# A change to a kernel

A Trainium2 kernel in Tile for eight cores. Each change is traced through the code before it is run; then its result is given, and at the end why.

## The reference

~~~python
import numpy as np
import jax
import jax.numpy as jnp
def _softmax(x, axis=-1):
    return jax.nn.softmax(x, axis=axis)
def _gelu(x):
    return jax.nn.gelu(x, approximate=True)
def _silu(x):
    return jax.nn.silu(x)
def _sigmoid(x):
    return jax.nn.sigmoid(x)
def _layernorm(x, axis=-1, eps=1e-05):
    m = jnp.mean(x, axis=axis, keepdims=True)
    v = jnp.var(x, axis=axis, keepdims=True)
    return (x - m) / jnp.sqrt(v + eps)
def _scatter_add(tgt, idx, src, axis=0):
    return tgt.at[idx].add(src)
def _segment_sum(src, seg, n):
    return jax.ops.segment_sum(src, seg, n)
kernel_name = 'mk_pixart_resid_d1_seqx_r8_b65e8d'
def setup_float32(seed: int=0):
    np.random.seed(seed)
    _w = jnp.asarray
    def _rec_inputs():
        import jax
        import jax.numpy as jnp
        _rk = jax.random.key(0)
        x = 7.22e-05 + 1 * jax.random.normal(jax.random.fold_in(_rk, 1), (4, 512, 128), jnp.float32)
        _lenS = 512 - jax.random.randint(jax.random.fold_in(_rk, 7), (4,), 0, max(1, 512 // 4) + 1, jnp.int32)
        _lenS2 = 77 - jax.random.randint(jax.random.fold_in(_rk, 8), (4,), 0, max(1, 77 // 4) + 1, jnp.int32)
        _ctx_1024P = jax.random.normal(jax.random.fold_in(_rk, 11), (4, 16, 128), jnp.float32)
        _ctx_1024c = jax.random.dirichlet(jax.random.fold_in(_rk, 511), 0.3 * jnp.ones((16,), jnp.float32), (4, 77))
        _ctx_1024t = jnp.einsum('bsk,bkd->bsd', _ctx_1024c, _ctx_1024P)
        _ctx_1024t = _ctx_1024t * jax.lax.rsqrt(jnp.mean(jnp.square(_ctx_1024t)) + 1e-12) * 0.953939
        ctx_1024 = 4.13588e-05 + 0.999923 * (_ctx_1024t + 0.3 * jax.random.normal(jax.random.fold_in(_rk, 611), (4, 77, 128), jnp.float32))
        condB_tau = jax.random.uniform(jax.random.fold_in(_rk, 12), (4,), jnp.float32, 0.0, 1.45372)
        fside_BxS2_0 = 0.0088954 + 1.00633 * jax.random.normal(jax.random.fold_in(_rk, 13), (4, 77), jnp.float32)
        return (x, ctx_1024, condB_tau, fside_BxS2_0)
    x, ctx_1024, condB_tau, fside_BxS2_0 = _rec_inputs()
    def _L0_xcond_setup():
        import jax, jax.numpy as jnp
        import numpy as np
        D_MODEL = 128
        N_HEADS = 16
        key = jax.random.key(0)
        ks = jax.random.split(key, 16)
        B, L, S, D = (4, 256, 256, D_MODEL)
        inp = {'q': jax.random.normal(ks[0], (B, L, D), jnp.float32), 'k': jax.random.normal(ks[1], (B, S, D), jnp.float32), 'v': jax.random.normal(ks[2], (B, S, D), jnp.float32), 'tau': jax.random.uniform(ks[3], (B, 1), jnp.float32, 0.5, 1.5), 'delta': jax.random.normal(ks[4], (B, S), jnp.float32)}
        s = 1.0 / np.sqrt(D)
        inp['Wq'] = jax.random.normal(ks[5], (D, D), jnp.float32) * s
        inp['bq'] = jnp.zeros((D,), jnp.float32)
        inp['Wk'] = jax.random.normal(ks[6], (D, D), jnp.float32) * s
        inp['bk'] = jnp.zeros((D,), jnp.float32)
        inp['Wv'] = jax.random.normal(ks[7], (D, D), jnp.float32) * s
        inp['bv'] = jnp.zeros((D,), jnp.float32)
        inp['Wo'] = jax.random.normal(ks[8], (D, D), jnp.float32) * s
        inp['bo'] = jnp.zeros((D,), jnp.float32)
        return inp
    _L0_xcond_all = _L0_xcond_setup()
    _L0_xcond_in = {k: v for k, v in _L0_xcond_all.items() if k in ('Wq', 'bq', 'Wk', 'bk', 'Wv', 'bv', 'Wo', 'bo')}
    del _L0_xcond_all
    def _L0_ffn_setup():
        import jax, jax.numpy as jnp
        import numpy as np
        N_HEADS = 4
        key = jax.random.key(0)
        k1, k2, k3, k4 = jax.random.split(key, 4)
        dmodel, n_experts, expert_size = (128, 64, 128)
        B, S = (4, 256)
        x = jax.random.normal(k1, (B, S, dmodel), dtype=jnp.float32)
        expert_sel = jax.random.normal(k2, (n_experts, dmodel), dtype=jnp.float32) * dmodel ** (-0.5)
        keys = jax.random.normal(k3, (n_experts, dmodel, expert_size), dtype=jnp.float32) * dmodel ** (-0.5)
        values = jax.random.normal(k4, (n_experts, expert_size, dmodel), dtype=jnp.float32) * (n_experts * expert_size) ** (-0.5)
        return {'x': x, 'expert_sel': expert_sel, 'keys': keys, 'values': values}
    _L0_ffn_all = _L0_ffn_setup()
    _L0_ffn_in = {k: v for k, v in _L0_ffn_all.items() if k in ('expert_sel', 'keys', 'values')}
    del _L0_ffn_all
    return {'x': x, 'ctx_1024': ctx_1024, 'condB_tau': condB_tau, 'fside_BxS2_0': fside_BxS2_0, 'L0_xcond_Wq': _L0_xcond_in['Wq'], 'L0_xcond_bq': _L0_xcond_in['bq'], 'L0_xcond_Wk': _L0_xcond_in['Wk'], 'L0_xcond_bk': _L0_xcond_in['bk'], 'L0_xcond_Wv': _L0_xcond_in['Wv'], 'L0_xcond_bv': _L0_xcond_in['bv'], 'L0_xcond_Wo': _L0_xcond_in['Wo'], 'L0_xcond_bo': _L0_xcond_in['bo'], 'L0_ffn_expert_sel': _L0_ffn_in['expert_sel'], 'L0_ffn_keys': _L0_ffn_in['keys'], 'L0_ffn_values': _L0_ffn_in['values']}
def reference_float32(x, ctx_1024, condB_tau, fside_BxS2_0, L0_xcond_Wq, L0_xcond_bq, L0_xcond_Wk, L0_xcond_bk, L0_xcond_Wv, L0_xcond_bv, L0_xcond_Wo, L0_xcond_bo, L0_ffn_expert_sel, L0_ffn_keys, L0_ffn_values):
    import jax
    import jax.numpy as jnp
    def _L0_xcond_ref(q, k, v, tau, delta, Wq, bq, Wk, bk, Wv, bv, Wo, bo):
        import jax, jax.numpy as jnp
        import numpy as np
        D_MODEL = 128
        N_HEADS = 16
        B, L, D = q.shape
        S = k.shape[1]
        H = N_HEADS
        E = D // H
        qh = (q @ Wq.T + bq).reshape(B, L, H, E)
        kh = (k @ Wk.T + bk).reshape(B, S, H, E)
        vh = (v @ Wv.T + bv).reshape(B, S, H, E)
        scale = 1.0 / np.sqrt(E).astype(np.float32)
        scores = jnp.einsum('blhe,bshe->bhls', qh, kh)
        scores = scores * tau[:, None, None, :] + delta[:, None, None, :]
        a = jax.nn.softmax(scale * scores, axis=-1)
        out = jnp.einsum('bhls,bshd->blhd', a, vh).reshape(B, L, D)
        return out @ Wo.T + bo
    def _L0_ffn_ref(x, expert_sel, keys, values):
        import jax, jax.numpy as jnp
        import numpy as np
        N_HEADS = 4
        B, S, d = x.shape
        n_experts = keys.shape[0]
        xf = x.reshape(-1, d)
        N = xf.shape[0]
        logits = xf @ expert_sel.T
        sel = jax.nn.sigmoid(logits)
        sel_val, sel_idx = jax.lax.top_k(sel, N_HEADS)
        gates = jnp.zeros((N, n_experts), dtype=x.dtype)
        gates = gates.at[jnp.arange(N)[:, None], sel_idx].set(sel_val)
        h = jnp.einsum('nd,kde->nke', xf, keys)
        scores = jax.nn.relu(h) * gates[:, :, None]
        out = jnp.einsum('nke,kev->nv', scores, values)
        return out.reshape(B, S, -1)
    x = x + _L0_xcond_ref(_layernorm(x, axis=-1), ctx_1024, ctx_1024, condB_tau[:, None], fside_BxS2_0, L0_xcond_Wq, L0_xcond_bq, L0_xcond_Wk, L0_xcond_bk, L0_xcond_Wv, L0_xcond_bv, L0_xcond_Wo, L0_xcond_bo)
    x = x + _L0_ffn_ref(_layernorm(x, axis=-1), L0_ffn_expert_sel, L0_ffn_keys, L0_ffn_values)
    return x
_drawn_inputs = setup_float32
def setup_float32(seed=0):
    import zlib
    import numpy as np
    out = dict(_drawn_inputs(seed))
    spreads = {'L0_xcond_bq': (0.0, 0.283),
     'L0_xcond_bk': (0.0, 0.8),
     'L0_xcond_bv': (0.0, 0.1),
     'L0_xcond_bo': (0.0, 0.1)}
    factors = {}
    for name, (base, spread) in spreads.items():
        noise = np.random.default_rng([zlib.crc32(name.encode()), seed]).standard_normal(out[name].shape)
        drawn = base * np.exp(spread * noise) if base else spread * noise
        out[name] = jnp.asarray(drawn.astype(out[name].dtype))
    for name, factor in factors.items():
        out[name] = (out[name] * factor).astype(out[name].dtype)
    return out
def setup_inputs():
    return {k: jnp.asarray(v).astype(jnp.bfloat16) for k, v in setup_float32(0).items()}
def reference(**inputs):
    out = reference_float32(**{k: v.astype(jnp.float32) for k, v in inputs.items()})
    return jax.tree.map(lambda v: v.astype(jnp.bfloat16), out)
~~~

## The kernel

This version passes the check below. Parts that the changes do not touch are left out, as marked.

~~~python
import math
import re
from contextlib import ExitStack
import concourse.tile as tile
from concourse import mybir, bass
from concourse.libnrt import PhysicalAddress, get_dma_mask_from_physical, logical_to_physical_core_id
BF = mybir.dt.bfloat16
F32 = mybir.dt.float32
ACT = mybir.ActivationFunctionType
OP = mybir.AluOpType
AX = mybir.AxisListType
BATCH = ("core_a", "core_b")
CORES = ("core_a", "core_b", "hbm")
NQ = 16
H0 = [0, 1, 3, 4, 5]
CR = [128, 128, 128, 128, 104]
# ... lines 17 to 36 stand in the diff
        "x": (BATCH, "hbm", None),
        "ctx_1024": (BATCH, None, None),
        "condB_tau": (BATCH,),
        "fside_BxS2_0": (BATCH, None),
        "L0_ffn_keys": (CORES, None, None),
        "L0_ffn_values": (CORES, None, None),
    }
class Op:
    def __init__(self, name, eng, fn, deps, lat, take, free, part, bank):
        self.name, self.eng, self.fn, self.lat, self.take, self.free, self.part, self.bank = name, eng, fn, lat, take, free, part, bank
        self.deps = [d for d in deps if d is not None]
def kernel(tc, ins, outs):
    nc = tc.nc
    out = outs[0]
    V, A, P, PL = nc.vector, nc.scalar, nc.tensor, nc.gpsimd
    ops = []
    def add(name, eng, dur, fn, deps=(), lat=None, take=None, free=None, part=None, ps=None):
        if isinstance(eng, dict):
            g = fn
        else:
            eng = {eng: dur}
            g = (lambda on: fn()) if fn else None
        bank = [b for b in [free if any(e != "NONE" for e in eng) else None, *(ps if isinstance(ps, list) else [ps])] if b]
        op = Op(name, eng, g, deps, lat, take, free, part, bank)
        op.index = len(ops)
        ops.append(op)
        return op
    with tc.sbuf_pool(name="sb", bufs=1) as sb, tc.psum_pool(name="psum", bufs=1) as psum, ExitStack() as stack:
        T = {}
# ... lines 66 to 68 left out
        acc = psum.tile([128, 512], F32, name="acc")
# ... lines 70 to 72 left out
        def sbank(name, dt=F32):
            k = SLOT[0]
            p = sm[k % 3][:, (k // 3) * 256:(k // 3 + 1) * 256]
            T[name] = p if dt == F32 else p.bitcast(dt)
            return T[name]
        def row(ap):
            return ap.rearrange("(a b) -> a b", a=1)
        xs = sb.tile([128, 2, 128], BF, name="xs")
# ... lines 81 to 83 left out
        bor = sb.tile([1, 256], BF, name="bor")
        boc = sb.tile([128, 1], BF, name="boc")
        colt = sb.tile([64, 1], F32, name="colt")
        colk = sb.tile([64, 2], F32, name="colk")
        colq = sb.tile([64, 2], F32, name="colq")
        colv = sb.tile([128, 1], F32, name="colv")
        colo = sb.tile([128, 1], F32, name="colo")
# ... lines 91 to 95 left out
        ident = sb.tile([128, 128], BF, name="ident")
        cmat = sb.tile([128, 128], BF, name="cmat")
        psel = sb.tile([64, 2, 2, 8, 4], BF, name="psel")
        eps = sb.tile([128, 1], F32, name="eps")
        ones = sb.tile([128, 128], BF, name="ones")
        warm = sb.tile([128, 256], BF, name="warm")
        mask8 = sb.tile([64, 8], BF, name="mask8")
        hm = sb.tile([128, 5, 3], BF, name="hm")
        ctxF = sb.tile([128, 640], BF, name="ctxF")
        mask = sb.tile([64, 8, 77], BF, name="mask")
        VA = sb.tile([128, 2, 5, 3, 9], BF, name="VA")
        QA = sb.tile([73, 2, 2, 128], BF, name="QA")
        NM = sb.tile([128, 2, 2, 73], BF, name="NM")
# ... lines 109 to 116 stand in the diff
        woC = sb.tile([128, 128], BF, name="woC")
        selT = sb.tile([128, 128], BF, name="selT")
        xnT = [sb.tile([128, 128], BF, name=f"xnT{j}") for j in range(2)]
        kb = [sb.tile([64, 77], BF, name=f"kb{g}") for g in range(2)]
        xcT = [sb.tile([128, 128], BF, name=f"xcT{j}") for j in range(2)]
        grow = [sb.tile([1, 64 * 128], BF, name=f"grow{j}") for j in range(2)]
        R = [[sb.tile([128, 512], BF, name=f"R{j}_{q}") for q in range(NQ)] for j in range(2)]
        osb = [sb.tile([128, 128], BF, name=f"osb{j}") for j in range(2)]
        def evac(name, dst, src, deps, n=128, bias=None, **kw):
            def f(on):
                d, s_ = dst(), src()
                if on == "ACT":
                    A.copy(d, s_) if bias is None else A.activation(d, s_, ACT.Identity, bias=bias)
                elif bias is None:
                    V.tensor_copy(d, s_)
                else:
                    V.tensor_scalar(d, s_, bias, None, OP.add)
            ta, td = 0.052 + n / 1200, n / 960
            if bias is not None:
                ta, td = ta + 0.09, td + 0.06
            return add(name, {"ACT": ta, "DVE": td}, None, f, deps, **kw)
        def ld(name, dst, src, dur=0.01, eng="SP", issue=0.38):
            e = {"SP": nc.sync, "POOL": PL}[eng]
            o = add("i_" + name, eng, issue if eng == "SP" else 0.57, lambda: e.dma_start(out=dst, in_=src), lat=1.0)
            return add("l_" + name, "DMAQ", dur, None, [o])
        def transp(name, src, deps, n=128, m=128):
            def f():
                p = sbank(name, BF)
                P.transpose(p[0:m, 0:n], src, ident[0:n, 0:n])
            return add(name, "PE", 0.066, f, deps + [c_id], take="s")
        def f():
            PL.memset(eps[:], 1e-5)
            PL.memset(ident[:], 0.0)
# ... lines 150 to 157 stand in the diff
        l_bk = ld("bk", colk[:], ins["L0_xcond_bk"][:].rearrange("(g p) -> p g", g=2), eng="POOL")
        l_tau = ld("tau", colt[:], ins["condB_tau"][:].partition_broadcast(64), eng="POOL")
        l_bq = ld("bq", colq[:], ins["L0_xcond_bq"][:].rearrange("(g p) -> p g", g=2), eng="POOL")
        l_dl = ld("dl", KA[72:73, 0:1232].rearrange("a (h s) -> a h s", s=77),
                  ins["fside_BxS2_0"][:].unsqueeze(1).to_broadcast([1, 16, 77]), issue=0.55)
        def ldw(name, dst, src, h):
            return ld(name, dst[:], ins[src][h * 4:h * 4 + 4].rearrange("k d e -> d k e"), 0.728)
        l_mk = [ldw("mk0", mk[0], "L0_ffn_keys", 0)]
        l_wv = ld("wv", wraw["v"][:], ins["L0_xcond_Wv"][:], 0.182)
        l_wo = ld("wo", wraw["o"][:], ins["L0_xcond_Wo"][:], 0.182)
        l_mk.append(ldw("mk1", mk[1], "L0_ffn_keys", 1))
        l_mv = [ldw("mv0", mvl[0], "L0_ffn_values", 0)]
        l_sel = ld("sel", sel[:], ins["L0_ffn_expert_sel"][:], 0.1, issue=0.55)
        l_bv = ld("bv", colv[:], ins["L0_xcond_bv"][:].rearrange("(p a) -> p a", a=1), eng="POOL")
        l_boc = ld("boc", boc[:], ins["L0_xcond_bo"][:].rearrange("(p a) -> p a", a=1))
        l_bor = ld("bor", bor[:].rearrange("a (r d) -> a r d", r=2), row(ins["L0_xcond_bo"][:]).unsqueeze(1).to_broadcast([1, 2, 128]), issue=0.55)
        l_mv.append(ldw("mv1", mvl[1], "L0_ffn_values", 1))
        c_gath = add("c_gath", "DVE", 1.08, lambda: V.memset(gath[:], 0.0))
        c_ones = add("c_ones", "POOL", 0.14, lambda: PL.memset(ones[:], 1.0))
        def f():
            with nc.allow_low_precision("a sum of zeros and one one"):
                V.tensor_reduce(mask8[:], ident[0:64, 0:64].rearrange("p (h i) -> p h i", i=8), AX.X, OP.add)
        c_m8 = add("c_m8", "DVE", 0.15, f, [c_id])
        c_qa = add("c_qa", "DVE", 0.35, lambda: V.tensor_copy(
            QA[64:73, :, :, :].rearrange("r j g t -> r (j g t)"), ident[64:73, 72:73].to_broadcast([9, 512])), [c_id])
# ... lines 183 to 190 stand in the diff
            T["cc"] = stack.enter_context(cm)
        w_in = add("w_in", "POOL", 1.0, f, [c_gath], lat=0.0)
        c_hot = []
        for g in range(2):
            def f(on, g=g):
                e = {"POOL": PL.tensor_copy, "DVE": V.tensor_copy, "ACT": A.copy}[on]
                e(KA[64:72, g * 616:(g + 1) * 616].rearrange("r (h s) -> r h s", s=77),
                  ident[64:72, 64:72].unsqueeze(2).to_broadcast([8, 8, 77]))
            c_hot.append(add(f"c_hot{g}", {"POOL": 0.68, "DVE": 0.42, "ACT": 0.65}, None, f, [c_id]))
        def f():
            PL.memset(NM[:], 0.0)
            PL.memset(NM[:, :, :, 72:73], 1.0)
        c_nm = add("c_nm", "POOL", 0.45, f)
        def f():
            PL.memset(hm[:], 1.0)
            for c in range(5):
                o_ = 128 * c - 77 * H0[c]
                PL.affine_select(out=hm[:, c, :], in_=hm[:, c, :], pattern=[[-77, 3]], compare_op=OP.is_ge, fill=0.0,
                                 base=o_, channel_multiplier=1)
                PL.affine_select(out=hm[:, c, :], in_=hm[:, c, :], pattern=[[77, 3]], compare_op=OP.is_ge, fill=0.0,
                                 base=76 - o_, channel_multiplier=-1)
        c_hm = add("c_hm", "POOL", 2.0, f)
        def f():
            for g in range(2):
                PL.tensor_copy(VA[:, g, :, :, 8:9], hm[:].unsqueeze(3))
        c_va = add("c_va", "POOL", 0.35, f, [c_hm])
        def f():
            perm = ident[0:64, 0:64].rearrange("k (r h i) -> k h r i", r=8, h=2)
            PL.tensor_copy(psel[:, 0, :, :, :], perm)
            PL.tensor_scalar(psel[:, 1, :, :, :], perm, -1.0, None, OP.mult)
        c_ps = add("c_ps", "POOL", 0.35, f, [c_id])
        def bc(i, dst, src):
            cc = T["cc"]
            n = cc.remote_dma_broadcast_einops(dst[:], src[:], remote_sem=cc.sems[i], repeat="R p k f -> S p R k f")
            cc.wait_inc(cc.sems[i], n, acquire=[dst[:]])
        w_rdy, o = [], None
        for i, (dst_, src_, l) in enumerate([(kch[0], mk[0], l_mk[0]), (kch[1], mk[1], l_mk[1]), (vch[0], mvl[0], l_mv[0]),
                                             (vch[1], mvl[1], l_mv[1])]):
            o = add(f"i_w{i}", "POOL", 0.06, lambda i=i, dst_=dst_, src_=src_: bc(i, dst_, src_), [l, w_in, l_bv, o], lat=0.37)
            w_rdy.append(add(f"w{i}", "DMAQ", 2.913, None, [o], lat=0.9))
        w_k, w_v = w_rdy[0:2], w_rdy[2:4]
        o = transp("tctx", ctx[:], [l_ctx], n=77)
        o_ctxT = evac("ctxT", lambda: ctxT[:], lambda: T["tctx"][:, 0:77], [o], n=77, free=o)
        o = transp("twk", wraw["k"][:], [l_wk])
        o_wkT = evac("wkT", lambda: wT["k"][:], lambda: T["twk"][:, 0:128], [o], free=o)
        o_ka = []
        for g in range(2):
            def f(g=g):
# ... lines 239 to 245 stand in the diff
        o = transp("twq", wraw["q"][:], [l_wq])
        o_wq = evac("wqT", lambda: wT["q"][:], lambda: T["twq"][:, 0:128], [o], free=o)
        def f(on):
            (A.copy if on == "ACT" else V.tensor_copy)(
                ctxF[:, 0:616].rearrange("d (h s) -> d h s", s=77), ctxT[:].unsqueeze(1).to_broadcast([128, 8, 77]))
        o_ctxF = add("ctxF", {"ACT": 0.62, "DVE": 0.42}, None, f, [o_ctxT, c_cp])
        o = transp("twv", wraw["v"][:], [l_wv])
        o = evac("wvT", lambda: wT["v"][:], lambda: T["twv"][:, 0:128], [o], free=o)
        def f():
            p = hbank("vp")
            for g in range(2):
                for c in range(5):
                    P.matmul(p[:, (g * 5 + c) * 24:(g * 5 + c + 1) * 24], ctxF[:, c * 128:(c + 1) * 128],
                             wT["v"][:, g * 64 + H0[c] * 8:g * 64 + H0[c] * 8 + 24], start=True, stop=True)
        o_vp = add("vp", "PE", 0.26, f, [o, o_ctxF], take="h")
        o_va = []
        for g in range(2):
            o_va.append(add(f"VA{g}", "DVE", 0.22, lambda g=g: V.tensor_tensor(
                VA[:, g, :, :, 0:8], T["vp"][:, g * 120:(g + 1) * 120].rearrange("p (c i e) -> p c i e", c=5, i=3),
                hm[:].unsqueeze(3).to_broadcast([128, 5, 3, 8]), OP.mult), [o_vp, c_hm, c_va] + o_va, free=o_vp if g else None, ps=o_vp))
        def f():
            p = sbank("tw")
            P.matmul(p[:, 0:128], wraw["o"][:], cmat[:], start=True, stop=True)
        o = add("twoC", "PE", 0.07, f, [l_wo, c_cm], take="s")
        o_woC = evac("woC", lambda: woC[:], lambda: T["tw"][:, 0:128], [o], free=o)
        o = transp("two", wraw["o"][:], [l_wo])
        o_wo = evac("woT", lambda: wT["o"][:], lambda: T["two"][:, 0:128], [o], free=o)
        def f():
            p = sbank("tbo")
            P.matmul(p[:, 0:1], cmat[:], boc[:], start=True, stop=True)
        o = add("tbo", "PE", 0.07, f, [l_boc, c_cm], take="s")
        o_colo = evac("colo", lambda: colo[:], lambda: T["tbo"][:, 0:1], [o], n=1, free=o)
        def f():
            p = sbank("tsel")
# ... lines 280 to 304 stand in the diff
                def f(j=j, g=g):
                    p = sbank(f"qp{j}{g}")
                    P.matmul(p[0:64, 0:128], wT["q"][:, g * 64:(g + 1) * 64], xnT[j][:], start=True, stop=True)
                o = add(f"q{j}{g}", "PE", 0.11, f, [o_xnT, o_wq], take="s")
                o_q.append(evac(f"QA{j}{g}", lambda j=j, g=g: QA[0:64, j, g, :], lambda j=j, g=g: T[f"qp{j}{g}"][0:64, 0:128],
                                [o, l_bq], bias=colq[:, g:g + 1], free=o))
            for g in range(2):
                o_red = []
                for b in range(2):
                    def f(j=j, b=b, g=g):
                        s1 = hbank(f"s1_{j}{g}{b}")
                        P.matmul(s1[:, 0:308], QA[:, j, g, :], KA[:, g * 616 + b * 308:g * 616 + (b + 1) * 308], start=True, stop=True)
                    o = add(f"s1_{j}{g}{b}", "PE", 0.158, f, [o_q[g], o_ka[g], l_dl, c_hot[g], c_qa], take="h")
                    def f(j=j, b=b, g=g):
                        V.tensor_reduce(NM[:, j, g, 64 + b * 4:68 + b * 4], T[f"s1_{j}{g}{b}"][:, 0:308].rearrange("t (h s) -> t h s", s=77),
                                        AX.X, OP.max, negate=True)
                    o_red.append(add(f"red{j}{g}{b}", "DVE", 0.385, f, [o, c_nm], free=o))
                o = transp(f"nmT{j}{g}", NM[:, j, g, :], o_red, m=73)
                o_nm.append(evac(f"nm{j}{g}", lambda j=j, g=g: QA[64:73, j, g, :], lambda j=j, g=g: T[f"nmT{j}{g}"][64:73, 0:128], [o], free=o))
            PT = sb.tile([128, 10, 128], BF, name=f"PT{j}")
            o_av = []
            for b, (c0, c1) in enumerate([(0, 4), (4, 8), (8, 10)]):
                def f(j=j, b=b, c0=c0, c1=c1):
                    s2 = hbank(f"s2_{j}{b}")
                    for c in range(c0, c1):
                        k0 = (c // 5) * 616 + (c % 5) * 128
                        P.matmul(s2[:, (c - c0) * 128:(c - c0 + 1) * 128], KA[:, k0:k0 + 128], QA[:, j, c // 5, :], start=True, stop=True)
                n = (c1 - c0) * 128
                o = add(f"s2_{j}{b}", "PE", 0.067 * (c1 - c0), f, [o_nm[c0 // 5], o_nm[(c1 - 1) // 5], c_pad] + o_ka, take="h")
                o = add(f"exp{j}{b}", "ACT", 0.052 + n / 1200, lambda j=j, b=b, PT=PT, c0=c0, c1=c1, n=n: A.activation(
# ... lines 335 to 347 stand in the diff
            def avv(j=j):
                return T[f"av{j}"][:, 0:144].rearrange("t (h e) -> t h e", e=9)
# ... lines 350 to 366 stand in the diff
            o_sq = add(f"sq{j}", "ACT", 0.25, lambda j=j, sq=sq: A.activation(sq[:], T[f"x2p{j}"][:, 0:128], ACT.Square, bias=colo[:]),
                       [o_x2], ps=o_x2)
            add(f"x2f{j}", "NONE", 0.0, None, [o, o_sq], lat=0.0, free=o_x2)
            def f(j=j, sq=sq):
                p = sbank(f"sp{j}")
                P.matmul(p[:, 0:1], sq[:], ones[:, 0:1], start=True, stop=True)
            o_sp = add(f"sp{j}", "PE", 0.03, f, [o_sq, c_ones], take="s")
            def f(j=j):
# ... lines 375 to 384 stand in the diff
            E = sb.tile([128, 64], F32, name=f"E{j}")
            m8 = sb.tile([128, 8], F32, name=f"m8{j}")
            gt = sb.tile([128, 64], BF, name=f"gt{j}")
            gT = sb.tile([64, 128], BF, name=f"gT{j}")
            o = add(f"lnv{j}", "ACT", 0.15, lambda j=j, lnv=lnv: A.activation(lnv[:], T[f"sp{j}"][:, 0:1], ACT.Ln, bias=eps[:], scale=1.0 / 128),
                    [o_sp], free=o_sp, lat=0.15)
            o1 = add(f"r2{j}", "ACT", 0.1, lambda lnv=lnv, r2=r2: A.activation(r2[:], lnv[:], ACT.Exp, scale=-0.5), [o], lat=0.15)
            o2 = add(f"hln{j}", "DVE", 0.07, lambda lnv=lnv, hln=hln: V.tensor_scalar(hln[:], lnv[:], -0.5, None, OP.mult), [o])
            o3 = add(f"E{j}", "ACT", 0.2, lambda j=j, E=E, r2=r2: A.activation(E[:], T[f"lp{j}"][:, 64:128], ACT.Exp, scale=r2[:]),
                     [o1, o_lp], lat=0.15, ps=o_lp)
            o3 = add(f"L{j}", "ACT", 0.15, lambda E=E: A.activation(E[:], E[:], ACT.Ln, bias=1.0), [o3], lat=0.15)
            o3 = add(f"S{j}", "ACT", 0.24, lambda E=E, hln=hln: A.activation(E[:], E[:], ACT.Exp, bias=hln[:], scale=-1.0), [o3, o2])
            om = add(f"m8{j}", "DVE", 0.135, lambda j=j, m8=m8: V.max(m8[:], T[f"lp{j}"][:, 0:64]), [o_lp], ps=o_lp)
            o = add(f"gt{j}", "DVE", 0.2, lambda j=j, gt=gt, m8=m8, E=E: V.scalar_tensor_tensor(
                gt[:], T[f"lp{j}"][:, 0:64], m8[:, 3:4], E[:], OP.is_ge, OP.mult), [o3, om], free=o_lp)
            o = transp(f"tg{j}", gt[:], [o], m=64)
            o = evac(f"gT{j}", lambda gT=gT: gT[:], lambda j=j: T[f"tg{j}"][0:64, 0:128], [o], free=o)
            o = ld(f"grow{j}", grow[j][:].rearrange("a (k t) -> a k t", t=128), gT[:], 0.1)
            ops[-2].deps.append(ops[-3])
            for c, n in enumerate([8, 8, 16, 16, 16]):
                e0 = len(G[j]) * 4
                t_ = sb.tile([128, n, 128], BF, name=f"G{j}_{c}")
                og = add(f"G{j}{c}", "POOL", 0.374 + n * 0.0625, lambda j=j, e0=e0, n=n, t_=t_: PL.partition_broadcast(
                    t_[:].rearrange("p k t -> p (k t)"), grow[j][:, e0 * 128:(e0 + n) * 128], channels=128), [o, c_lib] + o_G[j][-1:])
# ... lines 409 to 414 stand in the diff
            o_last = o_m = o_h = None
            for q in range(NQ):
                def f(j=j, q=q):
                    h = hbank(f"h{j}_{q}")
                    for i in range(4):
                        P.matmul(h[:, i * 128:(i + 1) * 128], kch[q // 8][:, q % 8, i, :], xcT[j][:], start=True, stop=True)
                o_h = add(f"h{j}_{q}", "PE", PEQ, f, [o_xcT[j], w_k[q // 8], o_h], take="h")
                def f(on, j=j, q=q):
                    if on == "ACT":
                        A.activation(R[j][q][:], T[f"h{j}_{q}"][:], ACT.Relu)
                    elif on == "DVE":
                        V.tensor_scalar(R[j][q][:], T[f"h{j}_{q}"][:], 0.0, None, OP.max)
                    else:
                        T[f"fused{j}_{q}"] = True
                o = add(f"r{j}_{q}", {"ACT": 0.478, "DVE": 0.6, "NONE": 0.0}, None, f, [o_h], free=o_h)
                def f(j=j, q=q):
                    if T.get(f"fused{j}_{q}"):
                        V.scalar_tensor_tensor(R[j][q][:], T[f"h{j}_{q}"][:], 0.0, G[j][q], OP.max, OP.mult)
                    else:
                        V.tensor_tensor(R[j][q][:], R[j][q][:], G[j][q], OP.mult)
                o = add(f"m{j}_{q}", "DVE", 0.335, f, [o, o_G[j][q], o_m], lat=0.16, part=o)
                o_m = o
                def f(j=j, q=q):
                    for i in range(4):
                        P.matmul(acc[:, j * 128:(j + 1) * 128], R[j][q][:, i * 128:(i + 1) * 128], vch[q // 8][:, q % 8, i, :],
                                 start=False, stop=(q == NQ - 1 and i == 3), skip_group_check=True)
                o_last = add(f"y{j}_{q}", "PE", PEQ, f, [o, w_v[q // 8], o_acc, o_last], lat=0.0 if q < NQ - 1 else None, ps="acc")
            o_fin.append(evac(f"osb{j}", lambda j=j: osb[j][:], lambda j=j: acc[:, j * 128:(j + 1) * 128], [o_last], ps="acc"))
        for j in range(2):
            o = add(f"send{j}", "POOL", 0.25, None, [o_fin[j]], lat=1.35)
            o = add(f"out{j}", "SP", 0.55, None, [o], lat=0.65)
# ... lines 446 to 453 stand in the diff
        with tc.manual_schedule():
            V.memset(warm[:], 0.5)
            A.preload_act_table_set("natural_log_exp_and_others")
            for tok in ORDER.split():
                if tok[0] == "f":
                    dummy(int(tok[1:]))
                else:
                    i, e, k = re.match(r"(\d+)([A-Z])(\d*)", tok).groups()
                    SLOT[0] = int(k or 0)
                    ops[int(i)].fn(ENG[e])
        cc = T["cc"]
# ... lines 465 to 486 left out
~~~

## The check

Each version is built for the chip and then run in the instruction-level simulator with its race detector on. The run must end, and the outputs must be finite and agree with the reference within bounds. A version can fail by a data race, a semaphore race, a deadlock, NaN or inf, wrong values, a read of memory that it has not written, or a refusal by the build. The simulator fills memory that was never written with NaN and refuses most reads of bytes that still belong to an earlier tile. Tile gives a tile its slot at its first write; tiles of one tag take their slots in the order in which the code first writes them, while other ready work may be reordered; a deadlock over slots is found when the kernel is built.

## Change 1, to the kernel above

~~~diff
--- before.py
+++ after.py
@@ -17,20 +17,20 @@
 SC = 1.0 / math.sqrt(8.0)
 NS, NH = 6, 4
 ORDER = """
-33S 1S 44D 3G 0G 48A 42D 39D 90D 150D 7S 5S 21S 29S 41D 11G 13G 9S 49A 43D f24 64P0 f1 62P1 15G 53G 91A 65A 63D 92A 151A
-152A 45D 50G 94D 17S f5 66P2 19S 69P3 75P4 93D 153D 70D 31G 95P5 72P1 96D 73D 46A 25S 71D 155P0 156A f1 84P5 47G 35S f1
-99P1 67A 100D 97P3 98A 51G 23S f1 157P2 76A 74A f1 107P0 27S f1 86P0 68D 101P1 103P2 108D 102D 104D 85A 109P3 159P1 158A
-f1 77P0 52G 163P1 110D f1 105P3 160A 106A 87A 161P2 54G 56G 78D 164D 82P4 f1 111P5 79D f1 113P3 162D 112A 83D f1 116P1
-154G 37S 169P0 f1 119P2 170D 114A 117A 120A 167P3 115P2 165P1 80P3 166A 118P 81A 168D f1 121P 122D f1 171P4 172D 123D
-173P0 174A 40G f1 176P1 177A 124P0 179P2 88P 180A 125D 175P5 f1 126P1 f1 178P 132P 128A 181P 127A f1 130P3 182D f1 131P4
-183D 210P3 139D 58G f1 184P2 133A 134A 214P0 135D 211D 136A 215D 185A 218P1 137A 138A 89G f1 186P0 140D 222P2 188A 192P
-226P3 f1 141P1 187D 190P5 f1 191P3 219A 223A 142D 193A 230P0 227D 234P1 143S 238P2 231A 194A 242P3 275P0 239A 195D 235D
-246P1 243D 279P2 283P3 196A 276A 280A 247D 287P0 291P1 250P2 199D 145G 197A 198A 284D 288A 146G 292A 200D 295P3 296A
-212D 201P2 216D 202D 299P0 213P 303P1 217P 220D 304D 224D 307P3 300A 221P 147G 311P0 251A 308A 228D 203S 232D 60G 236D
-315P1 254P2 225P 312A 148G 240D 244D 205G 319P3 229P 316A 258P0 233P 262P1 320A 259A 323P3 248D 252D 237P 263A 277D 255N
-324A 206G 281D 327P0 241P 331P1 285D 207G 289D 256D 278P 332A 293D 297D 266P3 208G 301D 282P 305D 309D 286P 245P 335P1
-313D 209G 290P 249P 317D 328A 321D 294P 298P 302P 306P 310P 149G 253P 314P 318P 267A 322P 257P 325D 329D 326P 336A 333D
-337D 330P 334P 338P 260D 264D 339A 270P0 268D f1 261P 271N 265P 272D 269P 273P 274D
+1S 11G 5S 0G 37D 9G 3S 13G 7S 42D 39D f19 63P0 40D 43D 41D 31S 48A 88D 90D 89D 91D 64D 15S 95D 29G f1 61P1 38G 21S f3
+71P2 62D 44A 92A 93A 65P3 68P4 96D 72A 94D 52G 49G 46G 83P0 66D 69D 17S 84D 19S f3 98P5 99D 25S f2 152P1 67D 81P3 100P2
+101D 73A 47A 79P4 102P0 50G 33S 70D f2 104P0 106P1 74P5 105D 53G 35S 107D 153A 156P2 103A 154P1 112P2 155A 51G 110P3
+113D f2 108P0 23S 111D 158P0 159D 75A 160P1 157A 82A 76P2 27S 161D 77D 109A f1 114P1 115A 78D 45G 116P3 117A f1 119P0
+166P1 f1 164P3 162P5 97G 120A 55G 122P2 167D 165D 118P0 123A 85P2 163A 121P f2 124P 57G 168P3 169A 170P0 125D 80A 173P1
+171A 126D 127P0 176P3 86D 128D f3 129P1 172P0 174A 177A 131A 175P f1 178P 179D 87G 130A 133P5 180D 209P2 135A 134P3
+213P0 181P4 217P1 136A 137D 138A 210D 141D 221P3 206P 207P 182D 183P2 139A 140A 225P2 214A 142D 184D 143P0 144D 222A
+185A 218A f1 188P4 226D 274P0 145S 278P3 187P5 208P 189A 190A 275D 147G 279A 191D 229P2 230D 148G 282P1 233P0 f1 237P3
+192A 283A 234D 241P2 149G 59G 193A 238A f1 286P1 195D 245P0 290P3 242D 249P2 194A 196D 211D 287A 197P3 294P1 212P 291A
+150G 253P3 215D 198D 216P 199S 295D 246A 250A 219D 201G 298P0 302P1 257P2 223D 220P 254A 299A 306P3 224P 202G 203G 227D
+258A 231D 303A 235D 261P0 239D 310P2 243D 228P 232P 262A 247D 307A 311A 251D 236P 276D 280D 255D 284D 288D 314P1 292D
+296D 315A 318P0 300D 240P 151G 304D 204G 265P3 322P2 326P1 277P 266A 259D 327A 263D 281P 267D 285P 323A 319N 244P 269P3
+289P 270A 248P 293P 297P 252P 271D 308D 256P 301P 312D 260P 305P 264P 268P 316D 272P 273A 205G 320D 330P1 334P2 331A
+324D 309P 335A 313P 317P 321P 328D 332D 336D 325P 329P 333P 337P 338D
 """
 def input_shard_spec():
     return {
@@ -109,8 +109,9 @@
         gath = sb.tile([128, 8, 256], BF, name="gath")
         mv = sb.tile([128, 2, 2], F32, name="mv")
         rstd = sb.tile([128, 2], F32, name="rstd")
-        xc = [sb.tile([128, 128], BF, name=f"xc{j}") for j in range(2)]
-        xn = [sb.tile([128, 128], BF, name=f"xn{j}") for j in range(2)]
+        xc = sb.tile([128, 2, 128], BF, name="xc")
+        xn = sb.tile([128, 2, 128], BF, name="xn")
+        shift = sb.tile([128, 128], BF, name="shift")
         st = sb.tile([128, 2, 6], F32, name="st")
         ctxT = sb.tile([128, 77], BF, name="ctxT")
         wT = {n: sb.tile([128, 128], BF, name="wT" + n) for n in "qkvo"}
@@ -150,8 +151,7 @@
             PL.affine_select(out=ident[:], in_=ident[:], compare_op=OP.not_equal, fill=1.0, base=0, pattern=[[-1, 128]],
                              channel_multiplier=1)
         c_id = add("c_id", "POOL", 0.75, f)
-        xv = ins["x"][0].rearrange("(j p h) d -> h p j d", j=2, h=2)
-        l_x = [ld(f"x{h}", xs[h * 64:(h + 1) * 64, :, :], xv[h], 0.182, eng=["SP", "POOL"][h], issue=0.55) for h in range(2)]
+        l_x = ld("x", xs[:], ins["x"][0].rearrange("(p i) d -> p i d", i=2), 0.182)
         l_ctx = ld("ctx", ctx[:], ins["ctx_1024"][0], 0.11)
         l_wk = ld("wk", wraw["k"][:], ins["L0_xcond_Wk"][:], 0.182)
         l_wq = ld("wq", wraw["q"][:], ins["L0_xcond_Wq"][:], 0.182)
@@ -183,8 +183,14 @@
         c_cm = add("c_cm", "DVE", 0.12, lambda: V.tensor_scalar(cmat[:], ident[:], -1.0 / 128, None, OP.add), [c_id])
         c_pad = add("c_pad", "DVE", 0.06, lambda: V.memset(KA[:, 1232:1256], 0.0))
         c_cp = add("c_cp", "DVE", 0.06, lambda: V.memset(ctxF[:, 616:640], 0.0))
-        c_mask = add("c_mask", "ACT", 0.7, lambda: A.activation(
-            mask[:], mask8[:].unsqueeze(2).to_broadcast([64, 8, 77]), ACT.Identity, scale=colt[:]), [c_m8, l_tau])
+        def f(on):
+            e = {"POOL": PL.tensor_copy, "DVE": V.tensor_copy, "ACT": A.copy}[on]
+            e(mask[:], mask8[:].unsqueeze(2).to_broadcast([64, 8, 77]))
+        c_mask = add("c_mask", {"POOL": 0.68, "DVE": 0.42, "ACT": 0.65}, None, f, [c_m8])
+        def f():
+            PL.tensor_copy(shift[:, 0:64], ident[:, 64:128])
+            PL.tensor_copy(shift[:, 64:128], ident[:, 0:64])
+        c_sh = add("c_sh", "POOL", 0.4, f, [c_id])
         def f():
             cm = tc.collective(replica_groups=[list(range(8))],
                                shared_outs=[kch[0][:], kch[1][:], vch[0][:], vch[1][:], gath[:]], sems=6)
@@ -239,7 +245,8 @@
                 p = sbank(f"kT{g}")
                 P.matmul(p[0:64, 0:77], wT["k"][:, g * 64:(g + 1) * 64], ctxT[:], start=True, stop=True)
             o = add(f"kT{g}", "PE", 0.09, f, [o_wkT, o_ctxT], take="s")
-            o = evac(f"kb{g}", lambda g=g: kb[g][:], lambda g=g: T[f"kT{g}"][0:64, 0:77], [o, l_bk], n=77, bias=colk[:, g:g + 1], free=o)
+            o = add(f"kb{g}", "DVE", 0.205, lambda g=g: V.tensor_scalar(
+                kb[g][:], T[f"kT{g}"][0:64, 0:77], colk[:, g:g + 1], colt[:], OP.add, OP.mult), [o, l_bk, l_tau], free=o)
             o_ka.append(add(f"KA{g}", "DVE", 0.39, lambda g=g: V.tensor_tensor(
                 KA[0:64, g * 616:(g + 1) * 616].rearrange("r (h s) -> r h s", s=77), kb[g][:].unsqueeze(1).to_broadcast([64, 8, 77]),
                 mask[:], OP.mult), [o, c_mask]))
@@ -280,25 +287,29 @@
             P.matmul(p[:, 0:128], sel[:], psel[:].rearrange("k a h r i -> k (a h r i)"), start=True, stop=True)
         o = add("tsel", "PE", 0.12, f, [l_sel, c_ps], take="s")
         o_sel = evac("selT", lambda: selT[:], lambda: T["tsel"][:, 0:128], [o], free=o)
-        o_acc = add("acc0", "PE", 0.2, lambda: P.matmul(acc[:, 0:256], ones[0:1, :], bor[:], start=True, stop=False, skip_group_check=True),
-                    [l_bor, c_ones], ps="acc")
         libt = sb.tile([128, 128], BF, name="libt")
         c_lib = add("lib", "POOL", 4.2, lambda: PL.partition_broadcast(libt[:], ones[0:1, :], channels=128), [c_ones])
         o_xcT, o_G, G = [], [[], []], [[], []]
+        aTs, o_aTs, o_at = [], [], []
+        o_ag, o_xn, o_xc = [], [], []
+        for i in range(2):
+            o = add(f"bst{i}", "DVE", 0.2, lambda i=i: V.bn_stats(st[:, i, :], xs[:, i, :]), [l_x])
+            o_ag.append(add(f"bag{i}", "DVE", 0.08, lambda i=i: V.bn_aggr(mv[:, i, :], st[:, i, :]), [o], lat=0.17))
+        o = add("ln", "ACT", 0.19, lambda: A.activation(rstd[:], mv[:, :, 1], ACT.Ln, bias=eps[:]), o_ag + [c_id], lat=0.14)
+        o = add("rstd", "ACT", 0.1, lambda: A.activation(rstd[:], rstd[:], ACT.Exp, scale=-0.5), [o], lat=0.15)
+        for i in range(2):
+            o_xn.append(add(f"xn{i}", "DVE", 0.225, lambda i=i: V.tensor_scalar(
+                xn[:, i, :], xs[:, i, :], mv[:, i, 0:1], rstd[:, i:i + 1], OP.subtract, OP.mult), [o]))
+            o_xc.append(add(f"xc{i}", {"DVE": 0.165, "POOL": 0.57}, None, lambda on, i=i: {"DVE": V, "POOL": PL}[on].tensor_scalar(
+                xc[:, i, :], xs[:, i, :], mv[:, i, 0:1], None, OP.subtract), [o_ag[i]]))
         o_av_free = None
         for j in range(2):
-            def f(j=j):
-                V.bn_stats(st[:, j, :], xs[:, j, :])
-                V.bn_aggr(mv[:, j, :], st[:, j, :])
-            o = add(f"stats{j}", "DVE", 0.4, f, l_x, lat=0.17)
-            o_st = o
-            o = add(f"ln{j}", "ACT", 0.19, lambda j=j: A.activation(rstd[:, j:j + 1], mv[:, j, 1:2], ACT.Ln, bias=eps[:]), [o, c_id], lat=0.14)
-            o = add(f"rstd{j}", "ACT", 0.1, lambda j=j: A.activation(rstd[:, j:j + 1], rstd[:, j:j + 1], ACT.Exp, scale=-0.5), [o], lat=0.15)
-            o = add(f"xn{j}", "DVE", 0.225, lambda j=j: V.tensor_scalar(
-                xn[j][:], xs[:, j, :], mv[:, j, 0:1], rstd[:, j:j + 1], OP.subtract, OP.mult), [o])
-            o_xc = add(f"xc{j}", {"DVE": 0.165, "POOL": 0.57}, None, lambda on, j=j: {"DVE": V, "POOL": PL}[on].tensor_scalar(
-                xc[j][:], xs[:, j, :], mv[:, j, 0:1], None, OP.subtract), [o_st])
-            o = transp(f"tx{j}", xn[j][:], [o])
+            lo, hi = j * 64, j * 64 + 64
+            def f(j=j, lo=lo, hi=hi):
+                p = sbank(f"tx{j}", BF)
+                for i in range(2):
+                    P.transpose(p[:, i * 64:i * 64 + 64], xn[lo:hi, i, :], ident[lo:hi, lo:hi])
+            o = add(f"tx{j}", "PE", 0.09, f, o_xn + [c_id], take="s")
             o_xnT = evac(f"xnT{j}", lambda j=j: xnT[j][:], lambda j=j: T[f"tx{j}"][:, 0:128], [o], free=o)
             o_q, o_nm = [], []
             for g in range(2):
@@ -335,13 +346,13 @@
                     PT[:, c0:c1, :].rearrange("s h t -> s (h t)"), T[f"s2_{j}{b}"][:, 0:n], ACT.Exp, scale=SC), [o], free=o)
                 def f(j=j, b=b, PT=PT, c0=c0, c1=c1):
                     if b == 0:
-                        sbank(f"av{j}")
+                        T[f"av{j}"] = acc[:, 256:400]
                     for c in range(c0, c1):
                         h0 = (c // 5) * 8 + H0[c % 5]
                         P.matmul(T[f"av{j}"][:, h0 * 9:(h0 + 3) * 9], PT[0:CR[c % 5], c, :],
                                  VA[0:CR[c % 5], c // 5, c % 5, :, :].rearrange("p i e -> p (i e)"),
                                  start=(c == 0), stop=(c == 9), skip_group_check=True)
-                o_av.append(add(f"av{j}{b}", "PE", 0.026 * (c1 - c0), f, [o] + o_va + o_av, take="s" if b == 0 else None, ps=o_av[0] if b else None,
+                o_av.append(add(f"av{j}{b}", "PE", 0.026 * (c1 - c0), f, [o] + o_va + o_av, take="v" if b == 0 else None, ps=o_av[0] if b else None,
                                 lat=0.05 if b < 2 else None))
             rc = sb.tile([128, 16], F32, name=f"rc{j}")
             at = sb.tile([128, 16, 8], BF, name=f"at{j}")
@@ -350,17 +361,19 @@
             o = add(f"rc{j}", "DVE", 0.17, lambda rc=rc, avv=avv: V.reciprocal(rc[:], avv()[:, :, 8]), o_av, ps=o_av[0])
             o = add(f"at{j}", "DVE", 0.205, lambda rc=rc, at=at, avv=avv: V.tensor_tensor(
                 at[:], avv()[:, :, 0:8], rc[:].unsqueeze(2).to_broadcast([128, 16, 8]), OP.mult), [o], free=o_av[0])
+            o_at.append(o)
             def f(j=j, at=at):
                 p = sbank(f"tat{j}", BF)
                 P.transpose(p[:, 0:128], at[:].rearrange("t h e -> t (h e)"), ident[:])
             o = add(f"tat{j}", "PE", 0.07, f, [o, c_id], take="s")
             aT = sb.tile([128, 128], BF, name=f"aT{j}")
             o_aT = evac(f"aT{j}", lambda aT=aT: aT[:], lambda j=j: T[f"tat{j}"][:, 0:128], [o, l_bv], bias=colv[:], free=o)
-            def f(j=j, aT=aT):
+            def f(j=j, aT=aT, lo=lo, hi=hi):
                 p = sbank(f"x2p{j}")
-                P.matmul(p[:, 0:128], xc[j][:], ident[:], start=True, stop=False)
-                P.matmul(p[:, 0:128], woC[:], aT[:], start=False, stop=True)
-            o_x2 = add(f"x2p{j}", "PE", 0.14, f, [o_aT, o_woC, o_xc], take="s")
+                for i in range(2):
+                    P.matmul(p[:, i * 64:i * 64 + 64], xc[lo:hi, i, :], ident[lo:hi, lo:hi], start=(i == 0), stop=False, skip_group_check=True)
+                P.matmul(p[:, 0:128], woC[:], aT[:], start=False, stop=True, skip_group_check=True)
+            o_x2 = add(f"x2p{j}", "PE", 0.1, f, [o_aT, o_woC, c_id] + o_xc, take="s")
             o = evac(f"xcT{j}", lambda j=j: xcT[j][:], lambda j=j: T[f"x2p{j}"][:, 0:128], [o_x2, o_colo], bias=colo[:], ps=o_x2)
             o_xcT.append(o)
             sq = sb.tile([128, 128], BF, name=f"sq{j}")
@@ -375,10 +388,8 @@
                 lp = sbank(f"lp{j}")
                 P.matmul(lp[:, 0:128], xcT[j][:], selT[:], start=True, stop=True)
             o_lp = add(f"lp{j}", "PE", 0.07, f, [o_xcT[j], o_sel], take="s")
-            def f(j=j, aT=aT):
-                P.matmul(acc[:, j * 128:(j + 1) * 128], aT[:], wT["o"][:], start=False, stop=False, skip_group_check=True)
-                P.matmul(acc[:, j * 128:(j + 1) * 128], ident[:], xs[:, j, :], start=False, stop=False, skip_group_check=True)
-            o_acc = add(f"acc{j + 1}", "PE", 0.14, f, [o_aT, o_wo, o_acc], ps="acc")
+            aTs.append(aT)
+            o_aTs.append(o_aT)
             lnv = sb.tile([128, 1], F32, name=f"lnv{j}")
             hln = sb.tile([128, 1], F32, name=f"hln{j}")
             r2 = sb.tile([128, 1], F32, name=f"r2{j}")
@@ -409,6 +420,17 @@
                 for i in range(n // 4):
                     o_G[j].append(og)
                     G[j].append(t_[:, i * 4:(i + 1) * 4, :].rearrange("p k t -> p (k t)"))
+        o_acc = add("acc0", "PE", 0.2, lambda: P.matmul(acc[:, 0:256], ones[0:1, :], bor[:], start=True, stop=False, skip_group_check=True),
+                    [l_bor, c_ones] + o_at, ps="acc")
+        for j in range(2):
+            lo, hi = j * 64, j * 64 + 64
+            aT, o_aT = aTs[j], o_aTs[j]
+            def f(j=j, aT=aT, lo=lo, hi=hi):
+                P.matmul(acc[:, j * 128:(j + 1) * 128], aT[:], wT["o"][:], start=False, stop=False, skip_group_check=True)
+                for i in range(2):
+                    P.matmul(acc[:, j * 128:(j + 1) * 128], (ident if i == j else shift)[lo:hi, :], xs[lo:hi, i, :],
+                             start=False, stop=False, skip_group_check=True)
+            o_acc = add(f"acc{j + 1}", "PE", 0.21, f, [o_aT, o_wo, o_acc, c_sh], ps="acc")
         PEQ = 0.264
         o_fin = []
         for j in range(2):
@@ -446,8 +468,8 @@
             add(f"store{j}", "DMAQ", 0.73, None, [o])
         def dummy(n):
             while n:
-                k = min(n, 2)
-                P.matmul(acc[:, 256:256 + k * 128], warm[:, 0:128], warm[:, 0:k * 128], start="warm" not in T, stop=False, skip_group_check=True)
+                k = 1
+                P.matmul(acc[:, 400:512], warm[:, 0:128], warm[:, 0:112], start="warm" not in T, stop=False, skip_group_check=True)
                 T["warm"] = True
                 n -= k
         ENG = {"P": "PE", "A": "ACT", "D": "DVE", "G": "POOL", "S": "SP", "N": "NONE"}
~~~

### Trace

1. Hunks in order.
- ORDER: new issue sequence, bank slots and dummy counts.
- `xc`, `xn` become [128,2,128]; new `shift` [128,128] bf16 (256 bytes per partition).
- `l_x`: one SP load into `xs` instead of two.
- `c_mask` loses its tau scale; `c_sh` fills `shift`.
- `kb{g}`: one DVE op with `colk` and `colt`.
- Layernorm hoisted out of the j loop; `tx{j}` becomes two 64-row transposes.
- `av{j}` moves from an `sm` slot to `acc[:, 256:400]`.
- `x2p{j}`: two 64-row matmuls plus `woC`.
- `acc0/1/2` move after the j loop; the residual goes through `ident`/`shift`.
- Dummies write `acc[:, 400:512]`.

2. Do the ORDER numbers still name the intended ops? Counting `add` calls: c_id 0, i_x 1, i_mv1 35, c_gath 37, c_mask 44, c_sh 45, w_in 46, i_w0..3 at 53/55/57/59, tctx 61, kT0 65, vp 76, lib 87, bst0 88, xn0 94, xc1 97, tx0 98, av00 118, x2p0 129, tx1 152, av10 172, x2p1 183, acc0..2 206–208, h0_0 209, osb0 273, h1_0 274, osb1 338. ORDER has `273A` and ends `338D`. The letters agree, for example `145S`, `97G`, `206P`. Removing two load ops and adding one explains the shift by one.

3. Is the token layout kept? Formerly `xs[h*64+p, j]` held token j*128+2p+h. Now `"(p i) d -> p i d"` puts token 2P+i at partition P. `tx{j}` reads `xn[lo:hi, i, :]` into columns i*64..i*64+63, so column i*64+p holds token 2(64j+p)+i = 128j+2p+i. The order is the old one, so `osb` keeps its rows for the left-out store. The single load moves bf16 to bf16 on SP, with no cast.

4. Does the residual land on the same rows? Output row m sums L[p,m]·xs[p,i]. For j=0,i=0, `ident[0:64]` gives m=p. For j=0,i=1, `shift[:, 64:128] = ident[:, 0:64]` gives m=64+p. For j=1,i=0, `shift[:, 0:64] = ident[:, 64:128]` gives m=p-64. For j=1,i=1, `ident[64:128]` gives m=p. All four match i*64+pp. `45G` precedes `207P`.

5. Legality of the 64-row operands. In `P.transpose(p[:, i*64:i*64+64], xn[lo:hi, i, :], ident[lo:hi, lo:hi])` both inputs start at partition lo, 0 or 64, with K=64. The bf16 output runs start at byte 0 or 128 and have even length, so every pair fills an aligned word. A second transpose clears bits, not data, so the first half survives.

6. `x2p{j}`: `start=(i == 0)` clears the bank's bits and writes columns 0:64; i=1 without start finds clear bits in 64:128 and overwrites; `woC` then adds to all 128. All three are in one op on PE, so no other start can come between. The second `sm` slot of that bank loses only bits, and no group is left open in an `sm` slot between ops now that `av` has left.

7. Can row tiles 0:64 and 64:128 write one bank together? The Trainium skill's PSUM page warns of a collision there. Row-64 writes occur in 152, 183 and 208. PE neighbours: 152 has K=128 dummies before it and K=128 `81P3` after. 183 follows `207P`, whose last matmul uses rows 0:64, but they write `acc` and an `sm` bank, which differ. 208 starts with the K=128 `aT` matmul. No adjacent pair from the two halves shares a bank.

8. `av` in the `acc` bank. Columns run to (13+3)*9=144, exactly 256..400; dummies begin at 400 and are 112 wide. av00 at c=0 clears all bits. Middle trip c=5: h0=8, columns 72..99, added or overwritten by bit. Last c=9: h0=13, columns 117..144. Dummies between 118, 121 and 124 use start=False after the first of `f19`, so they clear nothing. `172P0` clears again after `125D` and `126D` have been issued. Then `acc0` has start=True: would it destroy an open group? `178P 179D ... 180D ... 206P` shows both av groups finished and read first. After it, y and acc1/2 use start=False, and no later start targets `acc`.

9. DVE reads `acc` in rc/at while PE dummies write the same bank. All go through one tile `acc`, and Tile serialises same-bank accesses of two engines within a tensor. That covers bank conflict and the overwrite of av0 by av1.

10. Tau: `kb=(k+bk)*tau`, and `mask` is 0/1, so rows 0:64 of KA carry tau·k as before; row 72 delta is untouched. `colk` and `colt` are both F32, satisfying the VectorE rule that two pointer scalars share a dtype. `11G` and `9G` come before `66D`. `44A` comes after `39D` and before `67D`.

11. Layernorm: `88D 90D 89D 91D` then `92A 93A`, then `96D 94D`. `eps` comes from 0. `95D` and `97G` follow their bag ops, and both precede `129P1`. `98P5` follows 94 and 96.

12. Small-slot reuse. Slot 0: 63→64D, 83→84D, 102→103A, 108→109A, 127→128D, 143. Slot 1: 61→62D, 152→153A, 154→155A, 114→115A, 129. Slot 2: 71→72A, 100→101D, 156→157A, 85→86D, 183. Slot 3: 65→66D, 81→82A, 168→169A, 134→142D, 197. Slot 4: 68→69D, 79→80A, 181→182D, 188. Slot 5: 98→99D, 74→75A, 162→163A, 133→135A, 187. Each reader comes before the next writer in ORDER.

13. Large banks. `hbank` is left out; slots 0 to 3 are used. Slot 2: 112→113D, 76→78D, 122→123A, 209→210D, 225→226D, and finally 322→323A before `334P2`. Would the one fused tile `319N` be overwritten before `320D`? It sits in slot 0 from `318P0`, and no later P0 exists. Slot 3: 116→117A before `164P3`; 265→266A before `269P3`. These close.

14. Gates and weights: 147G before 211D, 149G before 227D, 151G before 259D, 203G before 292D, 205G before 324D. Loads 17, 23, 25, 35 precede sends 53, 55, 57, 59. `37D` precedes `46G`. Before 59 the POOL queue waits for grow0, which needs only the local gate chain and engine work ahead of it using kch/vch halves already sent by 53–57; no cycle between cores follows.

15. Attention inputs: `15S`, `47A`, `48A`, `42D`, 67D and 70D precede the s1/s2 users; s2 chunk 4 runs into the g=1 columns, written by 70D before `116P3`. `51G` precedes `77D`; VA is complete before `118P0`. `33S` and `38G` precede `206P`, `82A` precedes `207P`.

16. No fault was found. The riskiest new access is `av` sharing the bank that accumulates the output; it closes on `acc0` depending on `o_at`, honoured by `180D ... 206P`. The remaining doubt is the row-tile writes and the left-out helpers. The forecast is a pass.

Verdict before the run: it passes the check (chance of passing: 88 in 100).

### Result

The version passed the check.

## Why change 1 passed

A near version produced NaN or inf:

~~~text
concourse.bass_interp.WorkerFailure: Worker process crashed during simulation: 2 (exit code 1), 3 (exit code 1), 5 (exit code 1), 6 (exit code 1), 7 (exit code 1)
Worker 2 raised bass_rust.NonfiniteError: rc1_219 has 1024 nonfinite elements, 6.25%
(The other workers' errors are in this exception's `raised`, and on stderr.)
~~~

From that version to this one (the hunks that bear on the fault; 6 others are left out):

~~~diff
--- before.py
+++ after.py
@@ -18,18 +18,18 @@
 NS, NH = 6, 4
 ORDER = """
-1S 9G 3S 43D 49G 11G 5S 37D 42D 7S 91D 89D 0G 47A 38G 25S 27S 92D 90D 93A 19S f22 63P0 41D 33S 94A 40D 13G 64A 61P1 f1
-71P2 15S 72A 62D 39D 52G f3 68P3 95D 97D 69D 65P4 29G 17S 44A 46G 50G 31S 73A f1 155P5 66D 156D 23S 67D f1 99P0 74P3
-157P1 158D 85P2 159P5 48A f2 161P0 163P1 87P 21S 70D 100D 160A 162D 164D 53G 101P4 167P2 75A 51G 169P3 102A 168D 103P0
-76P0 170D 104A 165P1 105P1 166A 77D f1 107P2 83P5 f1 171P3 98G 172A 106D 78D 173P3 96G 108D 81P4 45G 84A 174A f1 176P1
-177A 113P0 f1 179P3 111P2 175P0 35S 86D 109P1 79P3 114D 178P 112D 180A f1 181P f1 115P5 110A 117P1 118A 182D 116D 183D
-80D f1 120P0 184P2 123P3 121A 185D f1 119P1 186P0 124A 187P 189A 188A f1 122P f1 125P 55G f1 191P5 f1 192P3 276P2 194A
-126D 127D 82D 195A 197A 196D f1 128P2 280P1 198A 284P0 277D 199A 200D 129D 281A 288P3 57G 292P2 201D 130P1 131P 133A f1
-202P5 289D 296P1 88G 203A 132D 285A 135P3 138A 137P 297D 300P3 193P 211P0 204S 293A 301D 215P1 139A 136P4 140D 212A 141A
-219P2 304P3 308P0 216D 220A 305D 223P1 144D 142A 227P2 224D 309A 312P3 316P0 143A 320P1 145D 146P2 206G 228A 324P2 317A
-207G 278D 321A 282D 325A 147D 148S 286D 279P 208G 290D 231P0 283P 235P1 232D 294D 287P 298D 302D 59G 306D 236A 328P2
-291P 209G 239P0 150G 243P1 295P 299P 310D 329A 151G 240A 244A 247P2 152G 313N 314D 210G 248A 213D 251P0 303P 307P 255P1
-318D 217D 221D 332P2 252A 336P3 214P 259P0 256A 218P 263P1 225D 222P 226P 322D 311P 229D 315P 233D 333A 230P 319P 153G
-323P 234P 237D 337A 241D 264A 238P 260A 242P 326D 330D 334D 327P 154G 331P 335P 338D 245D 249D 339P 267P2 340A 253D
-271P3 268A 257D 272A 246P 250P 254P 261D 258P 265D 262P 269D 266P 273D 270P 274P 275D
+1S 11G 5S 0G 37D 9G 3S 13G 7S 42D 39D f19 63P0 40D 43D 41D 31S 48A 88D 90D 89D 91D 64D 15S 95D 29G f1 61P1 38G 21S f3
+71P2 62D 44A 92A 93A 65P3 68P4 96D 72A 94D 52G 49G 46G 83P0 66D 69D 17S 84D 19S f3 98P5 99D 25S f2 152P1 67D 81P3 100P2
+101D 73A 47A 79P4 102P0 50G 33S 70D f2 104P0 106P1 74P5 105D 53G 35S 107D 153A 156P2 103A 154P1 112P2 155A 51G 110P3
+113D f2 108P0 23S 111D 158P0 159D 75A 160P1 157A 82A 76P2 27S 161D 77D 109A f1 114P1 115A 78D 45G 116P3 117A f1 119P0
+166P1 f1 164P3 162P5 97G 120A 55G 122P2 167D 165D 118P0 123A 85P2 163A 121P f2 124P 57G 168P3 169A 170P0 125D 80A 173P1
+171A 126D 127P0 176P3 86D 128D f3 129P1 172P0 174A 177A 131A 175P f1 178P 179D 87G 130A 133P5 180D 209P2 135A 134P3
+213P0 181P4 217P1 136A 137D 138A 210D 141D 221P3 206P 207P 182D 183P2 139A 140A 225P2 214A 142D 184D 143P0 144D 222A
+185A 218A f1 188P4 226D 274P0 145S 278P3 187P5 208P 189A 190A 275D 147G 279A 191D 229P2 230D 148G 282P1 233P0 f1 237P3
+192A 283A 234D 241P2 149G 59G 193A 238A f1 286P1 195D 245P0 290P3 242D 249P2 194A 196D 211D 287A 197P3 294P1 212P 291A
+150G 253P3 215D 198D 216P 199S 295D 246A 250A 219D 201G 298P0 302P1 257P2 223D 220P 254A 299A 306P3 224P 202G 203G 227D
+258A 231D 303A 235D 261P0 239D 310P2 243D 228P 232P 262A 247D 307A 311A 251D 236P 276D 280D 255D 284D 288D 314P1 292D
+296D 315A 318P0 300D 240P 151G 304D 204G 265P3 322P2 326P1 277P 266A 259D 327A 263D 281P 267D 285P 323A 319N 244P 269P3
+289P 270A 248P 293P 297P 252P 271D 308D 256P 301P 312D 260P 305P 264P 268P 316D 272P 273A 205G 320D 330P1 334P2 331A
+324D 309P 335A 313P 317P 321P 328D 332D 336D 325P 329P 333P 337P 338D
 """
 def input_shard_spec():
@@ -348,5 +347,5 @@
                 def f(j=j, b=b, PT=PT, c0=c0, c1=c1):
                     if b == 0:
-                        sbank(f"av{j}")
+                        T[f"av{j}"] = acc[:, 256:400]
                     for c in range(c0, c1):
                         h0 = (c // 5) * 8 + H0[c % 5]
@@ -369,17 +369,16 @@
             aT = sb.tile([128, 128], BF, name=f"aT{j}")
             o_aT = evac(f"aT{j}", lambda aT=aT: aT[:], lambda j=j: T[f"tat{j}"][:, 0:128], [o, l_bv], bias=colv[:], free=o)
-            def f(j=j, lo=lo, hi=hi):
+            def f(j=j, aT=aT, lo=lo, hi=hi):
                 p = sbank(f"x2p{j}")
                 for i in range(2):
-                    P.matmul(p[:, i * 64:i * 64 + 64], xc[lo:hi, i, :], ident[lo:hi, lo:hi], start=True, stop=False, skip_group_check=True)
-            o_x2a = add(f"x2a{j}", "PE", 0.09, f, o_xc + [c_id], take="s")
-            o_x2 = add(f"x2p{j}", "PE", 0.07, lambda j=j, aT=aT: P.matmul(
-                T[f"x2p{j}"][:, 0:128], woC[:], aT[:], start=False, stop=True, skip_group_check=True), [o_aT, o_woC, o_x2a], ps=o_x2a)
-            o = evac(f"xcT{j}", lambda j=j: xcT[j][:], lambda j=j: T[f"x2p{j}"][:, 0:128], [o_x2, o_colo], bias=colo[:], ps=o_x2a)
+                    P.matmul(p[:, i * 64:i * 64 + 64], xc[lo:hi, i, :], ident[lo:hi, lo:hi], start=(i == 0), stop=False, skip_group_check=True)
+                P.matmul(p[:, 0:128], woC[:], aT[:], start=False, stop=True, skip_group_check=True)
+            o_x2 = add(f"x2p{j}", "PE", 0.1, f, [o_aT, o_woC, c_id] + o_xc, take="s")
+            o = evac(f"xcT{j}", lambda j=j: xcT[j][:], lambda j=j: T[f"x2p{j}"][:, 0:128], [o_x2, o_colo], bias=colo[:], ps=o_x2)
             o_xcT.append(o)
             sq = sb.tile([128, 128], BF, name=f"sq{j}")
             o_sq = add(f"sq{j}", "ACT", 0.25, lambda j=j, sq=sq: A.activation(sq[:], T[f"x2p{j}"][:, 0:128], ACT.Square, bias=colo[:]),
-                       [o_x2], ps=o_x2a)
-            add(f"x2f{j}", "NONE", 0.0, None, [o, o_sq], lat=0.0, free=o_x2a)
+                       [o_x2], ps=o_x2)
+            add(f"x2f{j}", "NONE", 0.0, None, [o, o_sq], lat=0.0, free=o_x2)
             def f(j=j, sq=sq):
                 p = sbank(f"sp{j}")
~~~

Each `av{j}` is one accumulation group spread over three ops, so no other `start=True` may fall in its bank × quadrants until it ends. By the Trainium skill's PSUM page, such a matmul clears the has_written bits of the whole 2 KiB bank, and a later matmul without it then overwrites.

`T[f"av{j}"] = acc[:, 256:400]` keeps this. The only starts in `acc` are the first dummy, c=0 of each group and `acc0`. ORDER gives `172P0 ... 175P ... 178P` and, after `180D`, `206P`.

The near version took `sbank(f"av{j}")`. `sm[k % 3]` puts slots 0 and 3 in one bank, and its ORDER has `175P0 ... 79P3 ... 178P`. Op 79 (`twoC`, `start=True`) clears the bits between av10 and av11.

In av11, c=4 has h0=5 and overwrites heads 5 to 7. Its keys 512 to 615 belong only to heads 6 and 7, so `hm` zeroes head 5, whose denominator becomes 0 and whose reciprocal is inf. One head in 16 is the message's 6.25%, in `rc1`.

The near `x2a{j}` also had `start=True` on both halves, so `woC` would overwrite columns 0:64 (not run on its own); `start=(i == 0)` avoids that.

The trace in hindsight. The forecast was right. Step 8 decided it, tracing every start in the `acc` bank against the open `av` groups; step 6 closed the other bank-wide clear and noted that `av` had left the `sm` slots. Step 13 rested partly on the left-out `hbank`, and step 9 on Tile serialising one tensor's bank. The pass settles, in the simulator, the left-out-helper doubt of step 16. Nothing shown says that the simulator looks for a collision of row tiles, and the chip was not run, so the row-tile doubt rests on step 7.

To carry over. When an accumulation group spans several scheduled ops, list every `start=True` issued between its first and last matmul in the same PSUM bank and quadrants, counting slots that share the bank through an index such as `k % 3`.
